# A change to a kernel

A Trainium2 kernel in raw Bass. Each change is traced through the code before it is run; then its result is given, and at the end why.

## The inputs

From the reference program:

~~~python
kernel_name = 'mk_macaron_d1_jaxref_r8_41ccc1'
~~~

The reference program's inputs, by name, type and shape:

~~~text
L0_attn_x: float32 [1, 2048, 128]
L0_attn_W_kv: float32 [128, 32]
L0_attn_g_kv: float32 [32]
L0_attn_W_kdec: float32 [32, 128]
L0_attn_W_vdec: float32 [32, 128]
L0_attn_W_q: float32 [128, 64]
L0_attn_W_qdec: float32 [64, 128]
L0_attn_W_krope: float32 [128, 512]
L0_attn_W_qrope: float32 [64, 512]
L0_attn_W_o: float32 [128, 128]
L0_ffn_Wqkv: float32 [6, 128, 3072]
L0_ffn_q_scale: float32 [6, 64]
L0_ffn_k_scale: float32 [6, 64]
L0_ffn_Wo: float32 [6, 1024, 128]
L0_ffn_ln_g: float32 [6, 128]
L0_ffn_ln_b: float32 [6, 128]
L0_ffn_W1: float32 [6, 128, 682]
L0_ffn_b1: float32 [6, 682]
L0_ffn_W2: float32 [6, 341, 128]
L0_ffn_b2: float32 [6, 128]
~~~

## The kernel

This version passes the check below. Parts that the changes do not touch are left out, as marked.

~~~python
from contextlib import ExitStack
import numpy as np
import concourse.bass as bass
from concourse import mybir
class NormBuffers:
    def __init__(self, M, V, src, xc, sq, ve, rs, dg):
        self.M, self.V, self.src, self.xc, self.sq, self.ve, self.rs, self.dg = M, V, src, xc, sq, ve, rs, dg
ALU = mybir.AluOpType
ACT = mybir.ActivationFunctionType
F32 = mybir.dt.float32
BF16 = mybir.dt.bfloat16
X = mybir.AxisListType.X
P = 128
T = 2048
TILES = T // P
DEPTH = 6
HEADS = 16
DH = 64
WIN = 32
HU = 4
UT = HEADS // HU
UNITS = TILES * UT
KEYS = P + WIN
STRIP = 64
SKEYS = STRIP + WIN
INNER = 341
CH = [(0, 128), (128, 128), (256, 85)]
G = 4
GT = T // G
NEG = -1.0e30
LN_EPS = 1e-5
QR, KR, CD, RD = 64, 32, 8, 32
QD = CD + RD
QS = QD + 1
RMS_EPS = 1e-6
PAIRS = HEADS // 2
LAG_R, LAG_V, LAG_T, LAG_S, LAG_P, LAG_O, LAG_Y = 1, 2, 2, 4, 5, 6, 8
VR = 8
PHASE = dict(shift=0, mean=1, centre=1, square=1, var=2, eps=2, rstd=2, diag=2, spread=3, scale=3,
             gate=(4, 5, 6), gate_copy=(4, 5, 6), gelu=7, up=(7, 8, 9), prod=(7, 8, 9), down=11, add=11)
SEMAPHORES = (
    "const_in consts_ready x_in wq_in_0 wq_in_1 wq_in_2 wq_in_3 wv_in_0 wv_in_1 wv_in_2 wv_in_3 wo_in sc_in wf_in"
    " xs_in_0 xs_in_1 tab_ready qk_ready squared summed clamped inv_ready t1_ready t2_ready rotated_k rotated_q k_normed"
    " tr_ready tr_read s_ready k_carried maxed negated exped recip_ready weighted pt_ready pt_read v_ready v_read"
    " v_strips_0 v_strips_1 v_strips_2 v_strips_3"
    " o_ready ot_read y_ready x_b_ready"
    " sh_lo sh_hi mean_ready ln_centred ln_squared var_ready vare_ready pow_ready ln_diag rstd_ready ln_scaled ln_ready"
    " gate_clear gate_up gate_read gelu_ready up_ready prod_ready down_ready x_a_ready"
# ... lines 49 to 55 stand in the diff
def tables():
    f = np.float32
    half = np.arange(0, DH, 2, dtype=f)
    inv = (f(1.0) / (f(10000.0) ** (half / f(DH)))).astype(f)
    t = np.arange(T, dtype=f)
    fr = (t[:, None] * inv[None, :]).astype(f)
    fr = np.concatenate([fr, fr], -1)
    base = ((half + f(0.4 * DH)) / f(1.4 * DH)).astype(f)
    base = np.concatenate([base, base])
    local = (np.arange(T) % P - P // 2) / (WIN // 2)
    grow = base[None, :].astype(np.float64) ** local[:, None]
    cos, sin = np.cos(fr), np.sin(fr)
    sgn = np.concatenate([-np.ones(DH // 2), np.ones(DH // 2)])
    gain = float(DH) ** 0.5
    wc = np.stack([gain * cos * grow, cos / grow], 1)
    ws = np.stack([gain * sin * sgn * grow, sin * sgn / grow], 1)
    wc = wc.reshape(TILES, P, 2, DH).transpose(1, 0, 2, 3)
    ws = ws.reshape(TILES, P, 2, DH).transpose(1, 0, 2, 3)
    carry = (base.astype(np.float64) ** (P / (WIN // 2)))
    carry = np.concatenate([carry, carry])[:, None]
    i, j = np.arange(P)[:, None], np.arange(P)[None, :]
    at, js = np.arange(P)[:, None] % STRIP, np.arange(SKEYS)[None, :]
    band = np.where((js >= at) & (js <= at + WIN), 0.0, NEG)
    first = np.where((i < STRIP) & (js < WIN), NEG, band)
    wmask = np.stack([first, band], 1)
    causal = np.where(j <= i, 0.0, NEG)
    inv2 = (1.0 / 10000.0 ** (np.arange(0, RD, 2, dtype=f) / RD)).astype(f)
    fr2 = np.outer(t, inv2).astype(f)
    e2 = np.concatenate([fr2, fr2], -1)
    sg2 = np.concatenate([-np.ones(RD // 2), np.ones(RD // 2)])
    turn = np.concatenate([np.cos(e2).T, (np.sin(e2) * sg2).T] * 2)
    out = dict(ident=np.eye(P), wc=wc, ws=ws, carry=carry, wmask=wmask, causal=causal, turn=turn)
    return {k: np.ascontiguousarray(v, dtype=f) for k, v in out.items()}
def macaron_kernel(nc, i, c, out):
    with ExitStack() as ctx:
        def sb(name, shape, dt=F32):
            return ctx.enter_context(nc.sbuf_tensor(name, shape, dt))
        z = {n: ctx.enter_context(nc.semaphore(n)) for n in SEMAPHORES.split()}
        x_res = sb("x_res", [P, T])
        x_a = sb("x_a", [P, 1 + T])
        x_b = sb("x_b", [P, 1 + T])
        ident = sb("ident", [P, P])
        ident_h = sb("ident_h", [P, P], BF16)
        wmask = sb("wmask", [P, 2, SKEYS], BF16)
        causal = sb("causal", [P, P], BF16)
        carry_f = sb("carry_f", [P, 1])
        mean_w = sb("mean_w", [P, P])
        ones_w = sb("ones_w", [P, P])
        neg_half = sb("neg_half", [P, 2 * HU])
        zeros = sb("zeros", [P, P])
        x_dram = i["L0_attn_x"].rearrange("a (n p) d -> p (a n) d", p=P)
        out_dram = out.rearrange("a (n p) d -> p (a n) d", p=P)
        load_input(nc, z, c, x_dram, x_res, x_a, x_b, ident, ident_h, wmask, causal, carry_f, mean_w, ones_w, neg_half, zeros)
        outer_norm(nc, z, "na", 0, x_res, x_a, ident, mean_w, ones_w, neg_half)
        window_stack(nc, z, i, c, 0, G, x_a, x_b, ident, ident_h, wmask, carry_f, mean_w, ones_w, neg_half, zeros)
        mix(nc, z, 0, x_res, x_a)
        n1 = G + DEPTH * G
# ... lines 113 to 168 left out
        mm = pe.matmul(b.V[:, m:m + 1], b.sq(n)[:, m * P:(m + 1) * P], mean_w[:, 0:1], start=True, stop=True)
# ... lines 170 to 205 left out
        ps = st.enter_context(nc.psum_tensor(f"{tag}_ps", [P, 2, GT], F32))
# ... lines 207 to 239 left out
def window_stack(nc, z, i, c, k, q0, x_a, x_b, ident, ident_h, wmask, carry_f, mean_w, ones_w, neg_half, zeros):
    with ExitStack() as st:
        def sb(name, shape, dt=F32):
            return st.enter_context(nc.sbuf_tensor(f"{name}_{k}", shape, dt))
# ... lines 244 to 279 left out
        ps = st.enter_context(nc.psum_tensor(f"ps_{k}", [P, 8, 512], F32))
# ... lines 281 to 285 left out
        HV = slice(256, 512)
# ... lines 287 to 317 left out
        def _(sp):
# ... lines 319 to 333 left out
            def attention_scales(L):
                for q, name in enumerate(("L0_ffn_q_scale", "L0_ffn_k_scale")):
                    row = i[name][bass.ds(L, 1)]
                    sp.dma_start(qk_sc[:, q, :], row.to_broadcast([P, DH])).then_inc(z["sc_in"], 16)
                    sp.dma_start(qk_sw[:, q, 0:hf], row[:, hf:DH].to_broadcast([P, hf])).then_inc(z["sc_in"], 16)
                    sp.dma_start(qk_sw[:, q, hf:DH], row[:, 0:hf].to_broadcast([P, hf])).then_inc(z["sc_in"], 16)
# ... lines 340 to 395 left out
        def _(pool):
# ... lines 397 to 404 left out
            def slot(L, j, part):
# ... lines 406 to 421 left out
                if live(LAG_R):
                    n = (j - LAG_R) % 8
                    half = {"q": slice(0, QK // 2), "k": slice(QK // 2, QK)}
# ... lines 425 to 445 left out
        def _(pe):
# ... lines 447 to 485 left out
            def slot(L, j, part):
# ... lines 487 to 510 left out
                if live(LAG_S):
# ... lines 512 to 519 left out
                    for b in range(2):
                        pe.matmul(scores[:, b], ident_h[:, :], m, start=True, stop=False, skip_group_check=True)
                    for r in range(2):
                        for b, st in ((0, 0), (1, 1), (0, 1), (1, 0)):
                            q0s, h0 = STRIP * st, 64 * b
                            mm = pe.matmul(scores[q0s:q0s + STRIP, b, r, :], qkt[h0:h0 + 64, n, r, WIN + q0s:WIN + q0s + STRIP],
                                           qkt[h0:h0 + 64, n, 2 + r, q0s:q0s + SKEYS], start=False, stop=True, skip_group_check=True)
# ... lines 527 to 537 left out
                if p is not None:
# ... lines 539 to 555 left out
                if live(LAG_O):
# ... lines 557 to 562 left out
                    for r in range(HU // 2):
                        for st in range(2):
                            for b in range(2):
                                h = 2 * r + b
                                mm = pe.matmul(ps[64 * b:64 * b + 64, 6, 256 + r * P + st * STRIP:256 + r * P + (st + 1) * STRIP],
                                               vs[0:SKEYS, n, st, h, :], pt[0:SKEYS, n % 2, h, st * STRIP:(st + 1) * STRIP],
                                               start=True, stop=True, skip_group_check=True)
# ... lines 570 to 630 left out
        def _(dve):
# ... lines 632 to 667 left out
            def slot(L, j, part):
# ... lines 669 to 696 left out
                if live(LAG_Y) and (j - LAG_Y) % UT == UT - 1:
                    tile = (j - LAG_Y) // UT
                    dve.wait_ge(z["y_ready"], (L + L0) * TILES + (tile + 1))
                    cols = slice(tile % TILES * P + 1, tile % TILES * P + 1 + P)
# ... lines 701 to 710 left out
                if p is not None:
# ... lines 712 to 727 left out
        def _(dve):
            nc.vector.scalar_tensor_tensor(x_res[:, :], x_a[:, 1:1 + T], 0.5, x_res[:, :], ALU.mult, ALU.add).then_inc(z["mixed"], 1)
def store_output(nc, z, out_dram, x_res, ident):
    with ExitStack() as st:
        o_tok = st.enter_context(nc.sbuf_tensor("o_tok", [P, TILES, P], F32))
        tp = st.enter_context(nc.psum_tensor("turned_out", [P, 2, GT], F32))
        block = st.enter_context(nc.Block())
        @block.tensor
        def _(pe):
            for n in range(G):
                if n >= 2:
                    pe.wait_ge(z["out_ready"], n - 1)
                for m in range(4):
                    t = 4 * n + m
                    mm = pe.transpose(tp[:, n % 2, m * P:(m + 1) * P], x_res[:, t * P:(t + 1) * P], ident[:, :])
                mm.then_inc(z["out_t_ready"], 1)
        @block.vector
        def _(dve):
            for n in range(G):
                dve.wait_ge(z["out_t_ready"], n + 1)
                nc.vector.tensor_copy(o_tok[:, 4 * n:4 * n + 4, :].rearrange("p a d -> p (a d)"), tp[:, n % 2, :]).then_inc(z["out_ready"], 1)
        @block.sync
        def _(sp):
            for n in range(G):
                sp.wait_ge(z["out_ready"], n + 1)
                sp.dma_start(out_dram[:, 4 * n:4 * n + 4, :], o_tok[:, 4 * n:4 * n + 4, :]).then_inc(z["stored"], 16)
            sp.wait_ge(z["stored"], 16 * G)
def latent_attention(nc, z, i, c, q0, x_res, x_a, x_b, ident, ident_h, causal, mean_w, ones_w, neg_half, zeros):
    VW = CD + 1
    with ExitStack() as st:
        def sb(name, shape, dt=F32):
            return st.enter_context(nc.sbuf_tensor(name, shape, dt))
        wl_kv = sb("wl_kv", [P, KR])
        wl_q = sb("wl_q", [P, QR])
        g_kv = sb("g_kv", [KR, 1])
        wl_v = sb("wl_v", [KR, P])
        wl_o = sb("wl_o", [P, P])
        wr = {"q": sb("wr_q", [QR, PAIRS, P]), "k": sb("wr_k", [P, PAIRS, P])}
        ws = {n: sb("ws_" + n, [t.shape[0], P]) for n, t in wr.items()}
        wl_qd = sb("wl_qd", [QR, P])
        wl_kd = sb("wl_kd", [KR, P])
        qd = sb("qd", [P, T])
        kd = sb("kd", [P, T])
        mean_kv = sb("mean_kv", [KR, KR])
        kvc = sb("kvc", [KR, T])
        qc = sb("qc", [QR, T])
        lms = sb("lms", [P, GT // P])
        lrs = sb("lrs", [P, GT // P])
        turn = sb("turn", [P, T])
        qT = sb("qT", [P, 2, T])
        kT = sb("kT", [P, 2, T])
        ra = sb("ra", [P, 2, GT])
        rb = sb("rb", [P, 2, GT])
        vall = sb("vall", [P, TILES, HEADS, VW])
        vp = sb("vp", [P, 2, 2, TILES, 32])
        sel = sb("sel", [P, 2, VW])
        neg_ident = sb("neg_ident", [P, P])
# ... lines 785 to 790 stand in the diff
        lsq = ptl[0:KR, 0, 0, :]
        lrb = ptl[0:KR, 0, 1, :]
        ldg = ptl[:, 1, 0, :].rearrange("p (m w) -> p m w", w=P)
        oall = x_b[:, 1:1 + T].rearrange("p (t d) -> p t d", d=P)
        lot = ptl[:, 0, :, :]
        ps = st.enter_context(nc.psum_tensor("ps_l", [P, 8, 512], F32))
        scale = 1.0 / float(np.sqrt(np.float32(QD)))
        nb = NormBuffers(
            M=ps[:, 3, :], V=ps[:, 6, :], src=lambda n: x_res[:, n * GT:(n + 1) * GT],
            xc=lambda n: ptl[:, 2, n % 2, :], sq=lambda n: ptl[:, 3, n % 2, :],
            ve=nsmall[:, 0, :], rs=nsmall[:, 1, :], dg=ptl[:, 1, 1, :].rearrange("p (m w) -> p m w", w=P))
        WL = 16 * (8 + 6 * 2)
        WS, VS = len(wr), 2
        WZ = 6
        block = st.enter_context(nc.Block())
        first = [0, 3, 10, 21]
        NI = 36
        s_items = [(g, *it) for g in range(G)
                   for it in [("F", 4 * g + t, m) for t in range(4) for m in range(g)] + [("D",), ("A",), ("B",)]]
        t_items = [(g, *it) for g in range(G) for it in [("F", kt) for kt in range(4 * g)] + [("D",), ("A",), ("B",)]]
        AHEAD = 18
        rope_items = [(w, n) for n in range(G) for w in ("q", "k")]
        NR = len(rope_items)
        width = {"F": GT, "D": GT, "A": 3 * P, "B": 3 * P}
        TURN = {5: (0, 2), 19: (0, 3), 22: (1, 0), 29: (1, 1)}
        SUM = {2: (-1, 3), 7: (0, 0), 13: (0, 1), 25: (0, 2)}
        EARLY = {0: 2, 1: 3, 2: 4, 3: 5, 10: 6, 12: 7}
        ROPED = {4: 6, 11: 7}
        units = [(g, tuple(first[g] + j for j in js)) for g in range(G)
                 for js in [(2 * u, 2 * u + 1) for u in range(2 * g)] + [(4 * g,), (4 * g + 1, 4 * g + 2)]]
        def unit_after(pair, t):
            if t == 0:
                return (pair - 1, len(units) - 1) if pair >= 1 else None
            return next(((pair, u) for u, (g, js) in enumerate(units) if js[-1] == t - 1), None)
        def rope_after(pair, t):
            return t // 4 if t % 4 == 0 and t < 4 * NR and pair + 1 < PAIRS else None
        def turn_at(pair, t):
            p, g = TURN.get(t, (PAIRS, 0))
            return (pair + p, g) if pair + p < PAIRS else None
        def sum_at(pair, t):
            p, g = SUM.get(t, (-PAIRS, 0))
            return (pair + p, g) if pair + p >= 0 else None
        def scores_at(pair, t):
            ahead, y = divmod(t + AHEAD, NI)
            return (pair + ahead, y) if pair + ahead < PAIRS else None
        RING = (4, 0, 2)
        def keyed_bank(pair, t):
            return RING[(AHEAD + 2 * (pair * NI + t)) % 3]
        def score_bank(pair, y):
            n = pair * NI + y
            return RING[(n if n < AHEAD else AHEAD + 2 * (n - AHEAD) + 1) % 3]
        def last_unit(u):
            return u + 1 == len(units) or units[u + 1][0] != units[u][0]
        @block.sync
        def _(sp):
            sp.dma_start(wl_kv[:, :], i["L0_attn_W_kv"]).then_inc(z["wl_in"], 16)
            sp.dma_start(wl_q[:, :], i["L0_attn_W_q"]).then_inc(z["wl_in"], 16)
            with nc.allow_non_contiguous_dma(reason="a vector onto partitions"):
                sp.dma_start(g_kv[:, :], i["L0_attn_g_kv"].rearrange("(p a) -> p a", a=1)).then_inc(z["wl_in"], 16)
            sp.dma_start(wl_v[:, :], i["L0_attn_W_vdec"]).then_inc(z["wl_in"], 16)
            sp.dma_start(wl_o[:, :], i["L0_attn_W_o"]).then_inc(z["wl_in"], 16)
            sp.dma_start(wl_qd[:, :], i["L0_attn_W_qdec"]).then_inc(z["wl_in"], 16)
            sp.dma_start(wl_kd[:, :], i["L0_attn_W_kdec"]).then_inc(z["wl_in"], 16)
            sp.dma_start(turn[:, :], c["turn"]).then_inc(z["wl_in"], 16)
            hf = RD // 2
            for n, name in (("q", "L0_attn_W_qrope"), ("k", "L0_attn_W_krope")):
                src = i[name].rearrange("p (a h d) -> p a h d", h=2, d=RD)
                for h in range(2):
                    sp.dma_start(wr[n][:, :, 64 * h:64 * h + RD], src[:, :, h, :]).then_inc(z["wl_in"], 16)
# ... lines 860 to 873 stand in the diff
            def fill(n):
                t, value = fills[n]
                nc.gpsimd.memset(t, value).then_inc(z["wl_zero"], 1)
                pool.wait_ge(z["wl_zero"], n + 1)
            fill(0)
            for n in range(1, G + 2):
                if n <= G:
                    norm_rstd(nc, z, pool, nb, neg_half, q0 + n - 1, n - 1)
                if n >= 2:
                    pool.wait_ge(z["lat_mse"], n - 1)
                    if n >= 3:
                        pool.wait_ge(z["lat_diag"], n - 2)
                    nc.gpsimd.tensor_tensor(lrs[:, :], lms[:, :], neg_half[:, 0:GT // P], ALU.pow).then_inc(z["lat_pow"], 1)
                fill(n)
            pool.wait_ge(z["wl_in"], WL)
            pool.wait_ge(z["lat_pow"], G)
            pool.wait_ge(z["v_copied"], G)
            def pair_weights(pair):
                for m, n in enumerate(wr):
                    copy_on_pool(nc, ws[n][:, :], wr[n][:, pair, :],
                                 zeros[0:wr[n].shape[0], :]).then_inc(z["ws_ready"], 1)
                    pool.wait_ge(z["ws_ready"], pair * WS + (m + 1))
            def pair_values(pair, b):
                for h in range(2):
                    nc.gpsimd.tensor_tensor(vp[:, b, h, :, 0:VW], vall[:, :, pair * 2 + h, :],
                                            zeros[:, 0:VW].unsqueeze(1).to_broadcast([P, TILES, VW]), ALU.add).then_inc(z["vp_ready"], 1)
                    pool.wait_ge(z["vp_ready"], pair * VS + h + 1)
            def turned(pair, b, j):
                w, n = rope_items[j]
                dst = qT if w == "q" else kT
                pool.wait_ge(z["rb_ready"], 2 * (pair * NR + (j + 1)))
                for h in range(2):
                    rows = slice(64 * h, 64 * h + RD)
                    nc.gpsimd.tensor_tensor(dst[rows, b, n * GT:(n + 1) * GT], ra[rows, j % 2, :], rb[rows, j % 2, :], ALU.add).then_inc(z["roped"], 1)
                    pool.wait_ge(z["roped"], 2 * (pair * NR + j) + h + 1)
            pair_weights(0)
            pair_values(0, 0)
            for j in range(NR):
                turned(0, 0, j)
            pair_weights(1)
            for pair in range(1, PAIRS):
                for j in range(NR):
                    turned(pair, pair % 2, j)
                    if j == 1:
                        pair_values(pair, pair % 2)
                if pair + 1 < PAIRS:
                    pool.wait_ge(z["a_ready"], (pair + 1) * NR)
                    pair_weights(pair + 1)
        @block.tensor
        def _(pe):
            def latents(n):
                cols = slice(1 + n * GT, 1 + (n + 1) * GT)
                if n == 0:
                    pe.wait_ge(z["wl_in"], WL)
                    pe.wait_ge(z["wl_zero"], 1)
                else:
                    pe.wait_ge(z["lat_kv"], n)
# ... lines 931 to 956 left out
                    latent_spread(n - 2)
            pe.wait_ge(z["wl_zero"], WZ)
            for n in range(G):
                cols = slice(n * GT, (n + 1) * GT)
                pe.wait_ge(z["lat_kv"], n + 1)
                pe.wait_ge(z["lat_q"], n + 1)
                if n >= 1:
                    pe.wait_ge(z["qd_copied"], n)
                    pe.wait_ge(z["kd_copied"], n)
                pe.matmul(ps[:, 3, :], wl_qd[:, :], qc[:, cols], start=True, stop=True).then_inc(z["qd_mm"], 1)
                pe.matmul(ps[:, 6, :], wl_kd[:, :], kvc[:, cols], start=True, stop=True).then_inc(z["kd_mm"], 1)
                if n >= 2:
                    pe.wait_ge(z["v_copied"], n - 1)
                for m in range(4):
                    t = 4 * n + m
                    mm = pe.matmul(ps[:, 4 + n % 2, m * P:(m + 1) * P], kvc[0:KR, t * P:(t + 1) * P], wl_v[:, :], start=True, stop=True)
                mm.then_inc(z["v_mm"], 1)
            pe.wait_ge(z["v_copied"], G)
            pe.wait_ge(z["sel_ready"], 3)
            def rope(pair, j):
                w, n = rope_items[j]
                if j == 0:
                    pe.wait_ge(z["ws_ready"], (pair + 1) * WS)
                src = qc[:, n * GT:(n + 1) * GT] if w == "q" else x_a[:, 1 + n * GT:1 + (n + 1) * GT]
                pe.matmul(ps[:, 7, :], ws[w][:, :], src, start=True, stop=True).then_inc(z["a_ready"], 1)
            def heads_rows(h):
                return slice(64 * h, 64 * h + 64)
            def scores(pair, y):
                g, kind = s_items[y][0:2]
                b, bank, step = pair % 2, score_bank(pair, y), pair * NI + y - AHEAD
                if y == first[g]:
                    pe.wait_ge(z["roped"], pair * 2 * NR + 4 * (g + 1))
                if y == 0:
                    pe.wait_ge(z[f"qk_rows_{b}"], 64 * (pair // 2 + 1))
                    if pair >= 1:
                        pe.wait_ge(z["rows_cleared"], 2 * pair)
                if step >= 1:
                    pe.wait_ge(z["exped_l"], step)
                elif y >= 3:
                    pe.wait_ge(z["s_read"], y - 2 + (step == 0))
                if kind == "D":
                    for h in range(2):
                        pe.matmul(ps[:, bank + h, :], ident_h[:, :], causal[:, :].unsqueeze(1).to_broadcast([P, 4, P]),
                                  start=True, stop=False, skip_group_check=True)
                    for t in range(4):
                        for h in range(2):
                            cols = slice((4 * g + t) * P, (4 * g + t + 1) * P)
                            mm = pe.matmul(ps[:, bank + h, t * P:(t + 1) * P], qT[heads_rows(h), b, cols], kT[heads_rows(h), b, cols],
                                           start=False, stop=True, skip_group_check=True)
                else:
                    k0 = s_items[y][3] * GT if kind == "F" else g * GT
                    parts = {"F": lambda: ((s_items[y][2], 0, GT),), "A": lambda: ((4 * g + 1, 0, P), (4 * g + 2, P, 2 * P)),
                             "B": lambda: ((4 * g + 3, 0, 3 * P),)}[kind]()
                    for r, lo, w in parts:
                        for h in range(2):
                            mm = pe.matmul(ps[:, bank + h, lo:lo + w], qT[heads_rows(h), b, r * P:(r + 1) * P], kT[heads_rows(h), b, k0:k0 + w],
                                           start=True, stop=True, skip_group_check=True)
# ... lines 1014 to 1029 stand in the diff
                else:
                    pe.wait_ge(z["exped_l"], step - 2)
                if kind == "D":
                    for h in range(2):
                        pe.matmul(ps[:, bank + h, :], causal[:, :], ident_h[:, :].unsqueeze(1).to_broadcast([P, 4, P]),
                                  start=True, stop=False, skip_group_check=True)
                    for n in range(4):
                        for h in range(2):
                            cols = slice((4 * g + n) * P, (4 * g + n + 1) * P)
                            mm = pe.matmul(ps[:, bank + h, n * P:(n + 1) * P], kT[heads_rows(h), b, cols], qT[heads_rows(h), b, cols],
                                           start=False, stop=True, skip_group_check=True)
                else:
                    parts = {"F": lambda: ((t_items[t][2], 0, 0, GT),), "A": lambda: ((4 * g + 1, 2 * P, 0, 2 * P), (4 * g + 2, 3 * P, 2 * P, P)),
                             "B": lambda: ((4 * g, P, 0, 3 * P),)}[kind]()
                    for kt, q0, lo, w in parts:
                        for h in range(2):
                            mm = pe.matmul(ps[:, bank + h, lo:lo + w], kT[heads_rows(h), b, kt * P:(kt + 1) * P],
                                           qT[heads_rows(h), b, g * GT + q0:g * GT + q0 + w], start=True, stop=True, skip_group_check=True)
                mm.then_inc(z["t_ready"], 1)
            def outputs(pair, u):
                b = pair % 2
                g, js = units[u]
                pe.wait_ge(z["exped_l"], pair * NI + (js[-1] + 1))
                if u == 0:
                    pe.wait_ge(z["vp_ready"], (pair + 1) * VS)
                if u == 0 or units[u - 1][0] != g:
                    pe.wait_ge(z["osb_ready"], pair * G + (g + 1))
                def add(h, kt, j, src, q0, w, start):
                    strip = 2 * h + kt % 2
                    return pe.matmul(ps[32 * strip:32 * strip + 32, 6, q0:q0 + w], vp[:, b, h, kt, :], ptl[:, j % 4, h, src:src + w],
                                     start=start, stop=True, skip_group_check=True)
                for j in js:
                    kind = t_items[j][1]
                    if kind == "F":
                        kt = t_items[j][2]
                        for h in range(2):
                            mm = add(h, kt, j, 0, 0, GT, kt < 2)
                    elif kind == "D":
                        if g == 0:
                            for h in range(2):
                                pe.matmul(ps[64 * h + 32:64 * h + 64, 6, 0:P], zeros[:, 0:32], ptl[:, j % 4, h, 0:P],
                                          start=True, stop=True, skip_group_check=True)
                        for n in range(4):
                            for h in range(2):
                                mm = add(h, 4 * g + n, j, n * P, n * P, P, g == 0 and n == 0)
                    elif kind == "A":
                        for n, src, w in ((1, 0, 2 * P), (2, 2 * P, P)):
                            for h in range(2):
                                mm = add(h, 4 * g + n, j, src, 4 * P - w, w, False)
                    else:
                        for h in range(2):
                            mm = add(h, 4 * g, j, 0, P, 3 * P, False)
                mm.then_inc(z["pv_part"], 1)
            def summed(pair, g):
                pe.wait_ge(z["osb_ready"], pair * G + (g + 2))
                for t in range(4):
                    mm = pe.matmul(ps[:, 7, t * 2 * VW:(t + 1) * 2 * VW], osb[:, t * P:(t + 1) * P], sel[:, :, :],
                                   start=True, stop=True, skip_group_check=True)
                mm.then_inc(z["ol_summed"], 1)
            def first_rope(j):
# ... lines 1090 to 1096 stand in the diff
            for y in range(AHEAD):
                scores(0, y)
# ... lines 1099 to 1105 stand in the diff
            def bank_free(pair, t, rotated=0):
                ropes = sum(rope_after(pair, x) is not None for x in range(t + rotated))
# ... lines 1108 to 1114 stand in the diff
                    keyed(pair, t)
                    if rope_after(pair, t) is not None:
                        bank_free(pair, t)
                        rope(pair + 1, rope_after(pair, t))
                    if turn_at(pair, t) is not None:
                        bank_free(pair, t, 1)
                        maxima_turned(*turn_at(pair, t))
                    if sum_at(pair, t) is not None:
                        bank_free(pair, t, 1)
                        summed(*sum_at(pair, t))
                    if unit_after(pair, t) is not None:
                        outputs(*unit_after(pair, t))
                    if scores_at(pair, t) is not None:
                        scores(*scores_at(pair, t))
            outputs(PAIRS - 1, len(units) - 1)
            bank_free(PAIRS - 1, NI)
            summed(PAIRS - 1, G - 1)
            for n in range(G):
                pe.wait_ge(z["ol_normed"], PAIRS * G + 1)
                if n >= 2:
                    pe.wait_ge(z["lo_copied"], n - 1)
                for m in range(4):
                    mm = pe.transpose(ps[:, n % 2, m * P:(m + 1) * P], oall[:, 4 * n + m, :], ident[:, :])
                mm.then_inc(z["lo_tr"], 1)
                pe.wait_ge(z["lo_copied"], n + 1)
                if n >= 2:
                    pe.wait_ge(z["lo_added"], n - 1)
                pe.matmul(ps[:, 2 + n % 2, :], wl_o[:, :], lot[:, n % 2, :], start=True, stop=True).then_inc(z["lo_mm"], 1)
        @block.scalar
        def _(act):
            for n in range(G + 2):
                if n < G:
                    norm_square(nc, z, act, nb, q0 + n, n)
                if n >= 2:
                    act.wait_ge(z["lat_ready"], n - 1)
                    if n >= 3:
                        act.wait_ge(z["lat_ms"], n - 2)
                    nc.scalar.activation(lsq, ps[0:KR, 0, :], ACT.Square).then_inc(z["lat_sq"], 1)
                    nc.scalar.copy(qc[:, (n - 2) * GT:(n - 1) * GT], ps[0:QR, 1, :]).then_inc(z["lat_q"], 1)
            for n in range(G):
                cols = slice(n * GT, (n + 1) * GT)
                act.wait_ge(z["qd_mm"], n + 1)
                nc.scalar.copy(qd[:, cols], ps[:, 3, :]).then_inc(z["qd_copied"], 1)
                act.wait_ge(z["kd_mm"], n + 1)
                nc.scalar.copy(kd[:, cols], ps[:, 6, :]).then_inc(z["kd_copied"], 1)
            act.wait_ge(z["lat_spread"], G)
            act.wait_ge(z["lat_kv"], G)
            nc.scalar.copy(osb[:, 0:1], ident[:, 0:1]).then_inc(z["osb_ready"], 1)
            def exps(pair, t):
                w = width[t_items[t][1]]
                bank = keyed_bank(pair, t)
                act.wait_ge(z["t_ready"], pair * NI + (t + 1))
                nc.scalar.activation(ptl[:, t % 4, :, 0:w], ps[:, bank:bank + 2, 0:w], ACT.Exp, scale=scale).then_inc(z["exped_l"], 1)
            def outputs(pair, u):
                act.wait_ge(z["pv_part"], pair * len(units) + (u + 1))
                nc.scalar.copy(osb[:, :], ps[:, 6, :]).then_inc(z["osb_ready"], 1)
            for pair in range(PAIRS):
                for t in range(NI):
                    exps(pair, t)
                    if t == 1 and pair + 1 < PAIRS:
                        for h in range(2):
                            row = slice(64 * h + RD, 64 * h + RD + 1)
                            nc.scalar.activation(qT[row, (pair + 1) % 2, :], turn[row, :], ACT.Copy, scale=0.0).then_inc(z["rows_cleared"], 1)
                    unit = unit_after(pair, t)
                    if unit is not None and last_unit(unit[1]):
                        outputs(*unit)
            outputs(PAIRS - 1, len(units) - 1)
        @block.vector
        def _(dve):
# ... lines 1184 to 1188 left out
            def latent_scaled(n):
                cols = slice(n * GT, (n + 1) * GT)
                dve.wait_ge(z["lat_pow"], n + 1)
                if n >= 1:
                    dve.wait_ge(z["lat_rs"], n)
                nc.vector.tensor_tensor(ldg, ident[:, :].unsqueeze(1).to_broadcast([P, GT // P, P]),
                                        lrs[:, :].unsqueeze(2).to_broadcast([P, GT // P, P]), ALU.mult).then_inc(z["lat_diag"], 1)
                dve.wait_ge(z["lat_rs"], n + 1)
                dve.wait_ge(z["lat_q"], n + 1)
                nc.vector.tensor_copy(lrb, ps[0:KR, 2, :]).then_inc(z["lat_spread"], 1)
                dve.wait_ge(z["lat_spread"], n + 1)
                nc.vector.scalar_tensor_tensor(kvc[0:KR, cols], ps[0:KR, 0, :], g_kv[:, 0:1], lrb, ALU.mult, ALU.mult).then_inc(z["lat_kv"], 1)
            for n in range(G + 2):
                m = n - 1
                if n < G:
                    norm_centre(nc, z, dve, nb, q0 + n, n)
                if 1 <= n <= G:
                    norm_eps(nc, z, dve, nb, q0 + m, m)
                    norm_diagonal(nc, z, dve, nb, ident, q0 + m, m)
                    dve.wait_ge(z["rstd_ready"], q0 + m + 1)
                    nc.vector.tensor_tensor(x_a[:, 1 + m * GT:1 + (m + 1) * GT], nb.xc(m), nb.V, ALU.mult).then_inc(z["ln_scaled"], 1)
                if n >= 2:
                    latent_eps(n - 2)
                    latent_scaled(n - 2)
            dve.wait_ge(z["wl_zero"], WZ)
            for n in range(G):
                dve.wait_ge(z["v_mm"], n + 1)
                nc.vector.tensor_copy(vall[:, 4 * n:4 * n + 4, :, 0:CD],
                                      ps[:, 4 + n % 2, :].rearrange("p (t h d) -> p t h d", t=4, h=HEADS)).then_inc(z["v_copied"], 1)
            nc.vector.tensor_reduce(sel[:, :, :], ident[:, :].rearrange("p (h j c) -> p h c j", h=2, j=2)[:, :, 0:VW, :], X, ALU.add).then_inc(z["sel_ready"], 1)
            nc.vector.tensor_scalar(neg_ident[:, :], ident[:, :], -1.0, None, ALU.mult).then_inc(z["sel_ready"], 1)
            nc.vector.memset(lrec[:, :, :], 0.0).then_inc(z["ol_normed"], 1)
            dve.wait_ge(z["wl_zero"], WZ)
            nc.vector.memset(rtop[:, :, :], 0.0).then_inc(z["sel_ready"], 1)
            def rope(pair, j):
                n = rope_items[j][1]
                cols = slice(n * GT, (n + 1) * GT)
                if j >= 2 or pair >= 1:
                    dve.wait_ge(z["roped"], 2 * (pair * NR + (j - 1)))
                dve.wait_ge(z["a_ready"], pair * NR + (j + 1))
                nc.vector.tensor_tensor(ra[:, j % 2, :], ps[:, 7, :], turn[:, cols], ALU.mult).then_inc(z["ra_ready"], 1)
                for h in range(2):
                    swapped = slice(64 * h + RD, 64 * h + 2 * RD)
                    nc.vector.tensor_tensor(rb[64 * h:64 * h + RD, j % 2, :], ps[swapped, 7, :], turn[swapped, cols], ALU.mult).then_inc(z["rb_ready"], 1)
            def maxima(pair, y):
                g, kind = s_items[y][0:2]
                dve.wait_ge(z["s_ready_l"], pair * NI + (y + 1))
                bank = score_bank(pair, y)
                both = ps[:, bank:bank + 2, :]
                if kind == "F":
                    r, m = s_items[y][2:4]
                    e = nc.vector.tensor_reduce(rpm[:, g, :, r % 4, m], both, X, ALU.max)
                elif kind == "D":
                    e = nc.vector.tensor_reduce(rpm[:, g, :, :, 4], both.rearrange("p h (t k) -> p h t k", k=P), X, ALU.max)
                elif kind == "A":
                    nc.vector.tensor_reduce(rpm[:, g, :, 1, 5], both[:, :, 0:P], X, ALU.max)
                    e = nc.vector.tensor_reduce(rpm[:, g, :, 2, 5], both[:, :, P:3 * P], X, ALU.max)
                else:
                    e = nc.vector.tensor_reduce(rpm[:, g, :, 3, 5], both[:, :, 0:3 * P], X, ALU.max)
                e.then_inc(z["s_read"], 1)
                if kind == "B":
# ... lines 1250 to 1260 stand in the diff
                dve.wait_ge(z["ol_normed"], pair * G + (g + 1))
                nc.vector.reciprocal(lrec[:, :, :], both[:, :, :, CD:VW].rearrange("p t h a -> p t (h a)")).then_inc(z["ol_rec"], 1)
                dve.wait_ge(z["ol_rec"], pair * G + (g + 1))
                nc.vector.tensor_tensor(oall[:, 4 * g:4 * g + 4, pair * 2 * CD:(pair + 1) * 2 * CD].rearrange("p t (h d) -> p t h d", h=2),
                                        both[:, :, :, 0:CD], lrec[:, :, :].unsqueeze(3).to_broadcast([P, 4, 2, CD]), ALU.mult).then_inc(z["ol_normed"], 1)
            rope(0, 0)
            rope(0, 1)
            for y in range(AHEAD):
                if y in EARLY and y < 4:
                    rope(0, EARLY[y])
                maxima(0, y)
                if y in (4, 11):
                    maxima_turned(0, y // 11)
                if y in EARLY and y >= 4:
                    rope(0, EARLY[y])
            for pair in range(PAIRS):
                for t in range(NI):
                    if rope_after(pair, t) is not None:
                        rope(pair + 1, rope_after(pair, t))
                    if turn_at(pair, t) is not None:
                        maxima_turned(*turn_at(pair, t))
                    if sum_at(pair, t) is not None:
                        norm(*sum_at(pair, t))
                    if scores_at(pair, t) is not None:
                        maxima(*scores_at(pair, t))
            norm(PAIRS - 1, G - 1)
            for n in range(G):
                cols = slice(n * GT, (n + 1) * GT)
                dve.wait_ge(z["lo_tr"], n + 1)
                nc.vector.tensor_copy(lot[:, n % 2, :], ps[:, n % 2, :]).then_inc(z["lo_copied"], 1)
                dve.wait_ge(z["lo_mm"], n + 1)
                nc.vector.tensor_tensor(x_res[:, cols], ps[:, 2 + n % 2, :], x_res[:, cols], ALU.add).then_inc(z["lo_added"], 1)
_INS = ["L0_attn_x", "L0_attn_W_kv", "L0_attn_g_kv", "L0_attn_W_kdec", "L0_attn_W_vdec", "L0_attn_W_q", "L0_attn_W_qdec",
        "L0_attn_W_krope", "L0_attn_W_qrope", "L0_attn_W_o", "L0_ffn_Wqkv", "L0_ffn_q_scale", "L0_ffn_k_scale", "L0_ffn_Wo",
        "L0_ffn_ln_g", "L0_ffn_ln_b", "L0_ffn_W1", "L0_ffn_b1", "L0_ffn_W2", "L0_ffn_b2"]
def kernel(**inputs):
    import concourse.bacc as _bacc
    from concourse.bass_utils import run_bass_kernel_spmd as _run
    nc = _bacc.Bacc("TRN2", target_bir_lowering=False, num_devices=1)
    arrays, ins, consts = {}, {}, {}
    for name in _INS:
        a = np.ascontiguousarray(inputs[name])
        arrays[f"in_{name}"] = a
        ins[name] = nc.dram_tensor(f"in_{name}", a.shape, mybir.dt.from_np(a.dtype), kind="ExternalInput").ap()
    for name, a in tables().items():
        arrays[f"const_{name}"] = a
        consts[name] = nc.dram_tensor(f"const_{name}", a.shape, F32, kind="ExternalInput").ap()
    out = nc.dram_tensor("out_0", (1, T, P), F32, kind="ExternalOutput").ap()
    macaron_kernel(nc, ins, consts, out)
    r = _run(nc, [arrays], core_ids=[0])
    return r.results[0]["out_0"]
~~~

## The check

Each version is built for the chip and then run in the instruction-level simulator with its race detector on. The run must end, and the outputs must be finite and agree with the reference within bounds. A version can fail by a data race, a semaphore race, a deadlock, NaN or inf, wrong values, a read of memory that it has not written, or a refusal by the build. The simulator fills memory that was never written with NaN and refuses most reads of bytes that still belong to an earlier tile. The race detector takes semaphore waits and drains, with what follows from them, as order. Queue order serves between TensorE's matmuls and transposes, except in the row-tile case below; on another engine it does not order a compute instruction's write after an earlier compute instruction's read, whatever the distance. It also counts as data races, when nothing orders them, two engines on one PSUM bank and 32-partition quadrant, reads included; two matmuls from different row tiles of one tiling mode into one bank and quadrant; and two Pool instructions in which different Q7 cores both read or both write the same 16 partitions, the cores being counted from each operand's start partition. A wait on an engine's compute instruction covers its earlier compute instructions. Most reads of SBUF or PSUM bytes last written under another tensor's name are refused, padding included.

## Change 1, to the kernel above

~~~diff
--- before.py
+++ after.py
@@ -49,7 +49,7 @@
     " xt_ready x_res_ready mixed out_t_ready out_ready stored"
     " wl_in wl_zero ws_ready vp_ready lat_ready lat_sq lat_q lat_ms lat_mse lat_pow lat_diag lat_rs lat_spread lat_kv v_mm v_copied"
     " qd_mm kd_mm qd_copied kd_copied rows_cleared qk_rows_0 qk_rows_1"
-    " a_ready b_ready ra_ready rb_ready roped sel_ready s_ready_l s_read row_top m_ready m_read"
+    " a_ready b_ready ra_ready rb_ready roped sel_ready s_ready_l s_read row_top m_ready m_read m_landed"
     " t_ready exped_l pv_part osb_ready ol_summed ol_rec ol_normed"
     " lo_tr lo_copied lo_mm lo_added"
 )
@@ -785,6 +785,7 @@
         ptl = sb("ptl", [P, 4, 2, GT])
         rpm = sb("rpm", [P, G, 2, 4, 6])
         rtop = sb("rtop", [P, G, 2 * 4])
+        mtop = sb("mtop", [2 * 4, 2, P])
         osb = sb("osb", [P, GT])
         lrec = sb("lrec", [P, 4, 2])
         nsmall = sb("nsmall", [P, 2, GT // P])
@@ -860,14 +861,29 @@
                     for lo in (0, hf):
                         at = 64 * h + RD + lo
                         sp.dma_start(wr[n][:, :, at:at + hf], src[:, :, h, hf - lo:RD - lo]).then_inc(z["wl_in"], 16)
-            sp.wait_ge(z["qd_copied"], G)
-            sp.wait_ge(z["kd_copied"], G)
-            for pair in range(PAIRS):
+            def rows(pair):
                 if pair >= 2:
                     sp.wait_ge(z["t_ready"], (pair - 1) * NI)
                 for src, dst in ((qd, qT), (kd, kT)):
                     for h in range(2):
                         sp.dma_start(dst[64 * h + RD + 1:64 * h + QS, pair % 2, :], src[(2 * pair + h) * CD:(2 * pair + h + 1) * CD, :]).then_inc(z[f"qk_rows_{pair % 2}"], 16)
+            def maxima_laid(pair, g):
+                sp.wait_ge(z["m_read"], pair * G + (g + 1))
+                for h in range(2):
+                    sp.dma_start(qT[64 * h + RD:64 * h + RD + 1, pair % 2, g * GT:(g + 1) * GT].rearrange("a (t k) -> a t k", k=P),
+                                 mtop[4 * h:4 * h + 4, g % 2, :]).then_inc(z["m_landed"], 16)
+            sp.wait_ge(z["qd_copied"], G)
+            sp.wait_ge(z["kd_copied"], G)
+            rows(0)
+            rows(1)
+            maxima_laid(0, 0)
+            maxima_laid(0, 1)
+            for pair in range(PAIRS):
+                if 2 <= pair + 1 < PAIRS:
+                    rows(pair + 1)
+                for t in range(NI):
+                    if turn_at(pair, t) is not None:
+                        maxima_laid(*turn_at(pair, t))
         @block.gpsimd
         def _(pool):
             fills = [(mean_kv[:, :], 1.0 / KR), (kT[:, :, :], 1.0), (qT[:, :, :], 0.0), (vall[:, :, :, :], 1.0), (vp[:, :, :, :, :], 0.0), (rpm[:, :, :, :, :], -3.0e38)]
@@ -1014,16 +1030,12 @@
                 mm.then_inc(z["s_ready_l"], 1)
             def maxima_turned(pair, g):
                 pe.wait_ge(z["row_top"], pair * G + (g + 1))
-                for t in range(4):
-                    for h in range(2):
-                        mm = pe.matmul(ps[64 * h + RD:64 * h + RD + 1, 7, t * P:(t + 1) * P], rtop[:, g, 4 * h + t:4 * h + t + 1], neg_ident[:, :],
-                                       start=True, stop=True, skip_group_check=True)
-                mm.then_inc(z["m_ready"], 1)
+                pe.matmul(ps[0:8, 7, 0:P], rtop[:, g, :], neg_ident[:, :], start=True, stop=True).then_inc(z["m_ready"], 1)
             def keyed(pair, t):
                 b = pair % 2
                 g, kind = t_items[t][0:2]
                 if t == first[g]:
-                    pe.wait_ge(z["m_read"], pair * 2 * G + 2 * (g + 1))
+                    pe.wait_ge(z["m_landed"], 16 * 2 * (pair * G + (g + 1)))
                 bank, step = keyed_bank(pair, t), pair * NI + t
                 if step - 2 < PAIRS * NI - AHEAD:
                     pe.wait_ge(z["s_read"], step + AHEAD - (2 if step == 0 else 1))
@@ -1090,7 +1102,7 @@
                 if j >= 1:
                     pe.wait_ge(z["rb_ready"], 2 * j)
                 if j >= 6:
-                    pe.wait_ge(z["m_read"], 2 * (j - 5))
+                    pe.wait_ge(z["m_read"], j - 5)
                 rope(0, j)
             first_rope(0)
             first_rope(1)
@@ -1099,7 +1111,7 @@
                 if y in (4, 11):
                     pe.wait_ge(z["rb_ready"], 2 * ROPED[y])
                     if y == 11:
-                        pe.wait_ge(z["m_read"], 2)
+                        pe.wait_ge(z["m_read"], 1)
                     maxima_turned(0, y // 11)
                 if y in EARLY:
                     first_rope(EARLY[y])
@@ -1108,7 +1120,7 @@
                 turns = sum(turn_at(pair, x) is not None for x in range(t))
                 sums = sum(sum_at(pair, x) is not None for x in range(t))
                 pe.wait_ge(z["rb_ready"], 2 * ((pair + 1) * NR + ropes))
-                pe.wait_ge(z["m_read"], 2 * (pair * G + 2 + turns))
+                pe.wait_ge(z["m_read"], pair * G + 2 + turns)
                 pe.wait_ge(z["ol_normed"], 1 + pair * G - (pair >= 1) + sums)
             for pair in range(PAIRS):
                 for t in range(NI):
@@ -1250,11 +1262,10 @@
                     dve.wait_ge(z["s_read"], pair * NI + (y + 1))
                     nc.vector.tensor_reduce(rtop[:, g, :], rpm[:, g].rearrange("p h t s -> p (h t) s"), X, ALU.max).then_inc(z["row_top"], 1)
             def maxima_turned(pair, g):
-                b = pair % 2
                 dve.wait_ge(z["m_ready"], pair * G + (g + 1))
-                for h in range(2):
-                    row = slice(64 * h + RD, 64 * h + RD + 1)
-                    nc.vector.tensor_copy(qT[row, b, g * GT:(g + 1) * GT], ps[row, 7, :]).then_inc(z["m_read"], 1)
+                if pair * G + g >= 2:
+                    dve.wait_ge(z["m_landed"], 16 * 2 * (pair * G + g - 1))
+                nc.vector.tensor_copy(mtop[:, g % 2, :], ps[0:8, 7, 0:P]).then_inc(z["m_read"], 1)
             def norm(pair, g):
                 both = ps[:, 7, 0:4 * 2 * VW].rearrange("p (t h d) -> p t h d", h=2, d=VW)
                 dve.wait_ge(z["ol_summed"], pair * G + (g + 1))
~~~

### Trace

1. The hunks, in order.
- Semaphores: `m_landed` is added.
- Buffers: `mtop` is added, [8, 2, 128], fp32 by the default of `sb`, two slots by `g % 2`.
- SP: `rows(pair)` becomes a function. `maxima_laid` waits on `m_read`, issues two DMAs from `mtop` into rows 32 and 96 of `qT`, and adds 16 to `m_landed` for each.
- PE `maxima_turned`: eight one-row matmuls become one, into `ps[0:8, 7, 0:P]`.
- PE `keyed`: the wait moves from `m_read` to `m_landed`.
- PE `first_rope`, y == 11 and `bank_free`: `m_read` counts are halved.
- DVE `maxima_turned`: two copies into `qT` become one copy into `mtop`, with a wait on `m_landed` from the third turn on.

2. Is the new matmul right? The stationary operand `rtop[:, g, :]` is [128, 8] and the moving operand `neg_ident` is [128, 128]. The result is [8, 128], equal to minus the transposed maxima. It starts at partition 0 and fills 512 bytes of bank 7. `rtop` comes from "(h t)", so column 4h+t becomes partition 4h+t, and `mtop[4 * h:4 * h + 4, ...]` holds head h, tiles 0 to 3. The destination cut "a (t k)" takes them in that order, so the values and their layout agree.

3. Is the DVE copy legal, and are its bytes written before they are read? It reads one PSUM input in fp32 at partitions 0 to 7 and writes SBUF at partitions 0 to 7. All 8 x 128 values of a slot are written before `m_read` is raised, and SP waits for `m_read` at `pair * G + (g + 1)`. `mtop` costs 1 KiB per partition, and the visible buffers of this phase total roughly 156 KiB against about 208 KiB usable. That closes it.

4. Do the DMA shapes match? The destination is [1, 4, 128] on one partition, with its later dims inside that partition's row. The source is [4, 128]. Both name 512 elements in the same order. Whether the builder insists on equal ranks is not printed; the Trainium skill does not say, so nothing rests on it.

5. Do the halved counts agree? Turn n = pair*G+g now adds 1 to `m_read`. `first_rope(6)` waits for 1, after turn 0, and `first_rope(7)` for 2, after turn 1. `bank_free(0, 0)` waits for 0 + 2 + 0 = 2, both early turns. After t = 5, one turn has passed and the count is 3. At pair 1, t = 0, the wait is 4 + 2 = 6: four turns of pair 0 plus (1,0) and (1,1), turned at t = 22 and 29. Bank 7 is therefore free before each reuse.

6. Can SP stall the rest? It issues `rows(0)` and `rows(1)`, then turns (0,0) and (0,1). In pair 0 it then takes (0,2), (0,3), (1,0) and (1,1), the order in which DVE makes them. `rows(2)` comes at loop pair 1, waiting for `t_ready` 36, the end of pair 0's keyed items. `scores(2, 0)` at pair 1, t = 18 needs those rows, and nothing before it in SP's list waits for anything later. The last trip, pair 7, issues only (7,2) and (7,3), since `turn_at` refuses pair 8. No cycle appears.

7. Is the `qT` row ordered against other users? Scores of group g read columns of group g with row 32 still zero. All of them end before `row_top`, hence before `m_read` and the DMA. For pair 1 and later, ACT's clear raises `rows_cleared`, on which `scores(pair, 0)` waits; the chain runs on to the DMA. ACT clears the other buffer at t = 1 after `t_ready` pair*36+2, so the previous pair's `keyed` reads are over. The write itself is placed safely; what remains is how its completion is observed.

8. How many `m_landed` DMAs can be in flight at a wait? `keyed(0, 0)` waits for 16*2*(0+1) = 32, meaning both DMAs of (0,0). SP issues those after `m_read` 1, then passes `sp.wait_ge(z["m_read"], 2)` and issues the two of (0,1) without waiting on `m_landed`.

Does something hold (0,1) until (0,0) has landed? PE's turn at y = 11 waits for `rb_ready`, `m_read` 1 and `row_top` 2. DVE's copy for n = 1 skips its landed wait, because `if pair * G + g >= 2` is false. No link in the chain to `m_read` 2 includes `m_landed`.

Moreover `keyed(0, 0)` runs after the 18 early scores, so the (0,1) DMAs may well be issued when it waits.

9. Can queue order save it? All four DMAs are issued from SP. The Trainium skill's DMA page says completion is not FIFO per issuing engine, and that two in-flight DMAs sharing a semaphore let a wait pass on the later one's increments. Here increments from (0,1) can help to make 32 while (0,0) head 1 is still landing. Partial increments can mix. The value 32 can thus be met by different increments.

10. Do later waits share this? DVE at (0,2) waits for 32 before rewriting slot 0 while (0,1) may be in flight, so the slot could still be being read. At t = 10 PE waits for 96 while the next turn, (0,3), comes only at t = 19, so that wait is exact. The wait for 64 at t = 3, with turn (0,2) at t = 5, is exact too, since nothing else has been issued. At pair 1's t = 0 the wait is 160 while (1,1), turned at t = 29 of pair 0, may be in flight; the ambiguity returns for every pair. By contrast `qk_rows` is split by parity, and `wl_in` is waited only at its total.

11. Ranking. The values, banks, capacity and progress all hold by steps 2 to 7. The fault met first is the wait for 32 at `keyed(0, 0)` with four DMAs sharing `m_landed`. It depends on no particular schedule, as no order excludes the mix. An early read of the `qT` row would be its consequence. The forecast is a semaphore race on `m_landed`, with a builder objection to the DMA ranks as the small alternative.

Verdict before the run: it fails with a semaphore race (chance of passing: 8 in 100).

### Result

The version failed with a semaphore race.

~~~text
SemaphoreRace: PE (I-17424) waits for semaphore $208 m_landed >= 32, which can be met by SP (I-16632) (incremented it to 16), SP (I-16633) (incremented it to 32) and also by SP (I-16635) (incremented it to 48), SP (I-16636) (incremented it to 64): on hardware the wait may pass after either.
~~~

## Trying a fix

Step 8 found it. The wait for 32 is `keyed(0, 0)` on PE; I-16632 and I-16633 are turn (0,0)'s DMAs, I-16635 and I-16636 turn (0,1)'s. Each `mtop` slot needs its own semaphore, which also mends step 10's waits on DVE and in later pairs.

~~~diff
--- before.py
+++ after.py
@@ -50,5 +50,5 @@
     " wl_in wl_zero ws_ready vp_ready lat_ready lat_sq lat_q lat_ms lat_mse lat_pow lat_diag lat_rs lat_spread lat_kv v_mm v_copied"
     " qd_mm kd_mm qd_copied kd_copied rows_cleared qk_rows_0 qk_rows_1"
-    " a_ready b_ready ra_ready rb_ready roped sel_ready s_ready_l s_read row_top m_ready m_read m_landed"
+    " a_ready b_ready ra_ready rb_ready roped sel_ready s_ready_l s_read row_top m_ready m_read m_landed_0 m_landed_1"
     " t_ready exped_l pv_part osb_ready ol_summed ol_rec ol_normed"
     " lo_tr lo_copied lo_mm lo_added"
@@ -872,5 +872,5 @@
                 for h in range(2):
                     sp.dma_start(qT[64 * h + RD:64 * h + RD + 1, pair % 2, g * GT:(g + 1) * GT].rearrange("a (t k) -> a t k", k=P),
-                                 mtop[4 * h:4 * h + 4, g % 2, :]).then_inc(z["m_landed"], 16)
+                                 mtop[4 * h:4 * h + 4, g % 2, :]).then_inc(z[f"m_landed_{g % 2}"], 16)
             sp.wait_ge(z["qd_copied"], G)
             sp.wait_ge(z["kd_copied"], G)
@@ -1036,5 +1036,5 @@
                 g, kind = t_items[t][0:2]
                 if t == first[g]:
-                    pe.wait_ge(z["m_landed"], 16 * 2 * (pair * G + (g + 1)))
+                    pe.wait_ge(z[f"m_landed_{g % 2}"], 16 * 2 * ((pair * G + g) // 2 + 1))
                 bank, step = keyed_bank(pair, t), pair * NI + t
                 if step - 2 < PAIRS * NI - AHEAD:
@@ -1265,5 +1265,5 @@
                 dve.wait_ge(z["m_ready"], pair * G + (g + 1))
                 if pair * G + g >= 2:
-                    dve.wait_ge(z["m_landed"], 16 * 2 * (pair * G + g - 1))
+                    dve.wait_ge(z[f"m_landed_{g % 2}"], 16 * 2 * ((pair * G + g) // 2))
                 nc.vector.tensor_copy(mtop[:, g % 2, :], ps[0:8, 7, 0:P]).then_inc(z["m_read"], 1)
             def norm(pair, g):
~~~

Turn n now counts to 32 * (n // 2 + 1) on its slot's semaphore. Turn n + 2 cannot issue before DVE has seen that full count, since its copy precedes the `m_read` that SP awaits. So every uncounted increment follows the counted ones. G is even, so `g % 2` stays the parity across pairs. The maximum is 512 instead of 1024, for one more semaphore. The remaining risk is a data race on `qT` or bank 7 that the first message hid. Chance of passing: 88 in 100.

The patched version passed the check.

The run confirms that semaphores split by slot remove the race; the patched version was not run on a chip. The patch cures the fault, adds no wait and gives up no overlap. The cause says it "also mends step 10's waits on DVE", but the DVE wait at (0,2) needed no mending: PE's wait for 64 at t = 3 precedes that turn. The wait at pair 1's t = 0 did need it.

## Why change 1 failed

The Trainium skill's DMA page gives the rule: DMAs in flight on one semaphore can fill each other's count. Before the change DVE's own in-order copies raised `m_read`, so a count named one copy. On a chip the values could be wrong: `keyed` could read a `qT` row in which the new maxima have not yet landed. Likely k = 4 here (slowest dims 4 and 4), so each DMA adds 12 at once, and four make 48 before any data lands.

The trace in hindsight. The forecast was right, and steps 8 and 9 decided it.

Step 10 is false in "DVE at (0,2) waits for 32 before rewriting slot 0 while (0,1) may be in flight, so the slot could still be being read". PE's turn (0,2) at t = 5 follows its wait for 64 at t = 3, which needs all four DMAs issued so far. `m_ready` therefore carries their completion to DVE, and slot 0 is no longer being read. The rest of step 10 recounts correctly: 96 at t = 10 is exact, and 160 at pair 1 is ambiguous.

Step 4's rank doubt is settled: the patched version built and passed with the same DMA shapes.

To carry over. When a change adds DMAs that count on one shared semaphore, check at each wait whether every increment that it does not count is ordered after the wait or after the increments that it does count. If not, give each in-flight slot its own semaphore, or hold back the later DMAs until the counted ones have landed.
